# A change to a kernel

A Trainium2 kernel in raw Bass. Each change is traced through the code before it is run; then its result is given, and at the end why.

## The inputs

The reference program's inputs, by name, type and shape:

~~~text
L0_attn_x: float32 [1, 2048, 512]
L0_attn_ln1_g: float32 [512]
L0_attn_ln1_b: float32 [512]
L0_attn_ln2_g: float32 [512]
L0_attn_ln2_b: float32 [512]
L0_attn_tm_g: float32 [512]
L0_attn_tm_b: float32 [512]
L0_attn_time_decay: float32 [512]
L0_attn_time_first: float32 [512]
L0_attn_Wk: float32 [512, 512]
L0_attn_Wv: float32 [512, 512]
L0_attn_Wr: float32 [512, 512]
L0_attn_Wo: float32 [512, 512]
L0_attn_bo: float32 [512]
L0_attn_cm_g: float32 [512]
L0_attn_cm_b: float32 [512]
L0_attn_Wck: float32 [512, 2048]
L0_attn_Wcv: float32 [2048, 512]
L0_attn_Wcr: float32 [512, 512]
L0_ffn_gate_w: float32 [512, 32]
L0_ffn_e_bias: float32 [32]
L0_ffn_Wu: float32 [32, 512, 256]
L0_ffn_Wd: float32 [32, 256, 512]
L0_ffn_Wsu: float32 [512, 1024]
L0_ffn_Wsd: float32 [1024, 512]
~~~

## The kernel

This version passes the check below. Parts that the changes do not touch are left out, as marked.

~~~python
import concourse.bass as bass
from concourse import mybir
from contextlib import ExitStack
F = mybir.dt.float32
R = mybir.dt.float32r
HALF = mybir.dt.float16
I32 = mybir.dt.int32
U32 = mybir.dt.uint32
ALU = mybir.AluOpType
ACT = mybir.ActivationFunctionType
AX = mybir.AxisListType.X
P = 128
T, H = 2048, 512
NT = T // P
BT = 4
NB = NT // BT
BLK = BT * P
C = H // P
# ... lines 19 to 22 left out
E, EI, TOPK, GROUPS = 32, 256, 4, 4
# ... lines 24 to 35 left out
    def __init__(self, engine, sem, base=0):
        self.engine, self.sem, self.base, self.k = engine, sem, base, 0
# ... lines 38 to 45 left out
    engine.nop(nofuse=True)
def program(nc, a, out, scratch):
    ctx = ExitStack()
    sem_names = {}
    def sem(name):
        if name not in sem_names:
            sem_names[name] = ctx.enter_context(nc.semaphore(name))
        return sem_names[name]
    def at(name, shape, dt, kb):
        return nc.alloc_sbuf_tensor_at(name, shape, dt, offset=SBUF0 + int(kb * KB))
    with ctx:
# ... lines 57 to 59 left out
        hT_d = scratch("hT_d", [NB, P, 2, C, BLK])
# ... lines 61 to 64 left out
        open_rows = shx_d[T - BLK:T].rearrange("(n p) (u d) -> p n u d", p=P, u=2)
        spare_rows = [m[T:T + 2 * P].rearrange("(n p) (u d) -> p n u d", p=P, u=2) for m in (res_d, shx_d)]
        ident = at("ident", [P, P], F, 200.5)
        onesq = at("onesq", [P, P], F, 201)
# ... lines 69 to 79 left out
        wck = [[at(f"wck_{s}{q}", [P, C, BLK], R, 32 * n + 8 * q) for q in range(4)] for n, s in enumerate(("hi", "lo"))]
# ... lines 81 to 86 left out
        pv = at("pv", [P, C, H], F, 16)
        tmp0 = at("tmp0", [P, BT, H], F, 24)
# ... lines 89 to 92 left out
        xs = at("xs", [P, C, BLK + 1], F, 186)
        mix = [[at(f"mix_{s}{n}", [P, C, BLK], R, kb) for s, kb in zip(("hi", "lo"), kbs)]
# ... lines 95 to 98 left out
        mx = [at(f"mx{n}", [P, C, BLK], F, kb) for n, kb in enumerate((144, 172.5))]
        raws = {name: at(f"raw_{name}", [P, C, H], F, kb) for name, kb in (
            ("wr", 164.5), ("wcr", 72), ("wcv0", 88), ("wcv1", 88), ("wcv2", 172.5), ("wcv3", 172.5),
            ("wck0", 32), ("wck1", 40), ("wck2", 48), ("wck3", 56))}
        vmb = at("vmb", [P, C, P], F, 160.5)
# ... lines 104 to 106 left out
        tm_g, tm_b, decay, tf_g, om_g, tf_b, dsum, dwb, vm = (at(name, [P, C], F, 184.5 + n / 32) for n, name in enumerate(
            ("tm_g", "tm_b", "decay", "tf_g", "om_g", "tf_b", "dsum", "dwb", "vm")))
# ... lines 109 to 115 left out
        f2 = at("f2", [P, BT, H], F, 120)
        hb = at("hb", [P, BT, H], F, 128)
        xcT = [at(f"xcT_{s}", [P, C, BLK + 1], R, 136 + 8.0625 * n) for n, s in enumerate(("hi", "lo"))]
        rc = at("rc", [P, BT, H], F, 152.5)
        ra = at("ra", [P, 2, BLK], F, 160.5)
        ksp = [at(f"ksp_{s}", [P, 2, BLK], R, 164.5 + 4 * n) for n, s in enumerate(("hi", "lo"))]
        hT = [at(f"hT_{c}", [P, 2, BLK], R, kb) for c, kb in enumerate((172.5, 176.5, 196, 186))]
        gw = [at(f"gw_{s}", [P, C, E], R, 180.5 + 0.5 * n) for n, s in enumerate(("hi", "lo"))]
        gwf = at("gwf", [P, C, E], F, 181.5)
        sgT = at("sgT", [E, BLK], F, 182)
# ... lines 126 to 128 left out
        hT3 = at("hT3", [P, 2, C, BLK], R, 96)
        wsd = [at(f"wsd_{s}", [P, NSI, H], R, 32 + 16 * n) for n, s in enumerate(("hi", "lo"))]
        hTb = at("hTb", [P, 2, 2, C, BLK], R, 64)
# ... lines 132 to 141 left out
        before = at("before", [P, GROUPS, GROUPS], F, 181.5)
# ... lines 143 to 169 left out
        bank = [ctx.enter_context(nc.psum_tensor(f"bank{i}", [P, 512], F)) for i in range(8)]
        block = ctx.enter_context(nc.Block())
        RSQRT_STEPS = 2 + 9
        def rsqrt_of(dve, st, v, y, half, magic, t):
            st.do(nc.vector.tensor_scalar(half, v.bitcast(I32), 1, None, ALU.logical_shift_right))
            st.sync()
            st.do(nc.vector.tensor_scalar(magic, half, -1.0, float(0x5F3759DF), ALU.mult, ALU.add))
            guess = magic.bitcast(F)
            for _ in range(3):
                st.sync()
                st.do(nc.vector.scalar_tensor_tensor(out=t, in0=guess, scalar=-0.5, in1=guess, op0=ALU.mult, op1=ALU.mult))
                st.sync()
                st.do(nc.vector.tensor_tensor(t, t, v, ALU.mult))
                st.sync()
                st.do(nc.vector.scalar_tensor_tensor(out=y, in0=t, scalar=1.5, in1=guess, op0=ALU.add, op1=ALU.mult))
# ... lines 185 to 189 left out
        def stats(dve, st, src, eps):
            for j in range(BT):
                st.do(nc.vector.bn_stats(bns[:, j], src[:, j]))
            st.sync(apart=True)
            for j in range(BT):
                st.do(nc.vector.bn_aggr(bna[:, j], bns[:, j]))
            st.sync()
            st.do(nc.vector.tensor_scalar(nsc[:, 1], bna[:, :, 1], eps, None, ALU.add))
            st.sync()
        SETS = ((0, 1), (2, 3, 4, 5), (6, 7, 8, 9), (10, 11, 12, 13), (14, 15))
# ... lines 200 to 205 stand in the diff
                  **{f"wcv{q}": wcv[q // 2] for q in range(4)}}
        SPLIT_ORDER = ("wr", "wcv0", "wck0", "wcr", "wcv1", "wcv2", "wck1", "wck2", "wck3", "wcv3")
        def split_count(name):
            return SPLIT_ORDER.index(name) + 1
        def raw_loaded(name):
            return ("wcv_raw", 16 * int(name[3]) + 16) if name.startswith("wcv") else (f"{name}_raw", 16)
        def act_hi(act, name):
            hi, lo = SPLITS[name]
            loaded, count = raw_loaded(name)
            act.wait_ge(sem(loaded), count)
            nc.scalar.activation(flat(hi), flat(raws[name]), ACT.Copy).then_inc(sem("whi"), 1)
        def dve_lo(dve, name):
            hi, lo = SPLITS[name]
            dve.wait_ge(sem("whi"), split_count(name))
            nc.vector.tensor_tensor(flat(lo), flat(raws[name]), flat(hi), ALU.subtract).then_inc(sem("wlo"), 1)
        def dve_params(dve, st):
            dve.wait_ge(sem("pt_in"), 16 * 4)
            st.do(nc.vector.tensor_tensor(tf_g[:], tf[:], tm_g[:], ALU.mult))
            st.do(nc.vector.tensor_tensor(tf_b[:], tf[:], tm_b[:], ALU.mult))
            st.sync()
# ... lines 226 to 232 stand in the diff
            n, m = len(cur), len(prev)
            v, y, t = (chain_f[:, k, 0:2 * n + m] for k in range(3))
            for k, tile in enumerate(prev):
                st.do(nc.vector.bn_stats(bns1[:, k], xt(tile)))
            for k, tile in enumerate(cur):
                if tile % 2 == 0:
                    dve.wait_ge(sem(f"part_in{tile // 2}"), 16)
                st.do(nc.vector.bn_stats(bns0[:, k], xt(tile)))
# ... lines 241 to 246 left out
            if cur:
                st.do(nc.vector.tensor_scalar(v[:, 0:n], bna0[:, 0:n, 1], EPS_OUT, None, ALU.add))
                st.do(nc.vector.tensor_scalar(v[:, n:2 * n], bna0[:, 0:n, 1], 1.0 + EPS_IN, EPS_OUT * EPS_IN,
                                              ALU.mult, ALU.add))
            if prev:
                st.do(nc.vector.tensor_scalar(v[:, 2 * n:], bna1[:, 0:m, 1], EPS_IN, None, ALU.add))
            st.sync()
            rsqrt_of(dve, st, v, y, chain_i[:, 0, 0:2 * n + m], chain_i[:, 1, 0:2 * n + m], t)
            if prev:
                first = prev[0]
                nc.vector.tensor_copy(r2[:, first:first + m], y[:, 2 * n:]).then_inc(sem("norm_in"), 1)
                nc.vector.scalar_tensor_tensor(out=nm2[:, first:first + m], in0=bna1[:, 0:m, 0], scalar=-1.0,
                                               in1=y[:, 2 * n:], op0=ALU.mult, op1=ALU.mult).then_inc(sem("norm_in"), 1)
            if middle:
                middle()
            if cur:
# ... lines 263 to 265 left out
                for k, tile in enumerate(cur):
                    st.do(nc.vector.scalar_tensor_tensor(out=xt(tile), in0=xt(tile), scalar=bna0[:, k, 0:1],
                                                         in1=g1b[:, 0], op0=ALU.subtract, op1=ALU.mult))
                st.do(nc.vector.tensor_copy(mean0[:, first:first + n], bna0[:, 0:n, 0]))
                st.do(nc.vector.tensor_copy(rstd0[:, first:first + n], y[:, 0:n]))
                st.sync()
                for k, tile in enumerate(cur):
                    st.do(nc.vector.scalar_tensor_tensor(out=xt(tile), in0=xt(tile), scalar=y[:, n + k:n + k + 1],
                                                         in1=g1b[:, 1], op0=ALU.mult, op1=ALU.add))
                st.sync()
        def dve_mix(dve, b):
            if b >= 2:
# ... lines 278 to 284 stand in the diff
                dve.wait_ge(sem("mix_in"), b * C + C)
                nc.vector.tensor_copy(xs[:, :, 0:1], xs[:, :, BLK:BLK + 1]).then_inc(sem("xs_free"), 1)
        def pool_mix_lo(pool, b):
            hi, lo = mix[b % 2]
            for c in range(C):
                pool.wait_ge(sem("mixhi_in"), b * C + c + 1)
                nc.gpsimd.tensor_tensor(lo[:, c], mx[b % 2][:, c], hi[:, c], ALU.subtract).then_inc(sem("mixlo_in"), 1)
        def stage1_vector(dve):
            st = Steps(dve, sem("s1_dve"))
            for g in range(4):
                dve_set(dve, st, g)
# ... lines 296 to 305 stand in the diff
            dve.wait_ge(sem("wv_in"), 16)
            for c in range(C):
                nc.vector.scalar_tensor_tensor(out=pv[:, c], in0=bank[c][:], scalar=tm_g[:, c:c + 1], in1=wv[:, c],
# ... lines 309 to 319 stand in the diff
            dve.wait_ge(sem("bob_in"), 16)
            nc.vector.tensor_tensor(sbc[:], bank[1][:], bob[:], ALU.add).then_inc(sem("sbc_in"), 1)
            dve.wait_ge(sem("sbc_in"), 1)
            return front
        def act_decay(act, t):
            if t >= 8:
                act.wait_ge(sem("m_done"), t - 7)
            nc.scalar.activation(dec[:, t % 8], tdb[:], ACT.Exp, scale=ages[:, t:t + 1]).then_inc(sem("dec_in"), 1)
        def act_norm(act, g):
            act.wait_ge(sem("norm_in"), 2 * g + 2)
            for t in SETS[g]:
                nc.scalar.activation(xt(t), xt(t), ACT.Identity, bias=nm2[:, t:t + 1],
                                     scale=r2[:, t:t + 1]).then_inc(sem("n1_in"), 1)
# ... lines 333 to 339 stand in the diff
            act.wait_ge(sem("mix_in"), b * C + c + 1)
            nc.scalar.activation(hi[:, c], mx[b % 2][:, c], ACT.Copy).then_inc(sem("mixhi_in"), 1)
        def act_turned(act, b):
            for c in range(C):
                act_shifted(act, b, c)
                if c:
                    act_mix_hi(act, b, c - 1)
            act_mix_hi(act, b, C - 1)
        def act_gate(act, b, j):
            t = b * BT + j
            act.wait_ge(sem("z_in"), t + 1)
            if b == 0:
                act.wait_ge(sem("pv_in"), C)
            if t >= BT + 2:
                act.wait_ge(sem(f"zo_st{t % 2}"), 16 * (t // 2) - 16 * BT // 2)
            nc.scalar.activation(f2[:, j] if b == 0 else zo[t % 2][:], bank[6 + t % 2][:],
                                 ACT.Sigmoid).then_inc(sem("z_free"), 1)
        def stage1_scalar(act):
# ... lines 358 to 367 left out
            for c in range(C):
                nc.scalar.activation(unused[:], ages_row[:], ACT.Exp, scale=decay[:, c:c + 1],
                                     accum_out=dsum[:, c:c + 1]).then_inc(sem("dsum_in"), 1)
                act.wait_ge(sem("dsum_in"), c + 1)
# ... lines 372 to 375 left out
            act_hi(act, "wcv0")
            for t in range(12, NT):
                act_decay(act, t)
            act_norm(act, 3)
            act_turned(act, 0)
            act_norm(act, 4)
            act_hi(act, "wck0")
            act_turned(act, 1)
# ... lines 384 to 412 stand in the diff
                           allow_small_or_imprecise_dtypes=True).then_inc(sem("ages_in"), 1)
            nc.gpsimd.iota(ages_row[:], [[1, T]], base=0, channel_multiplier=0,
                           allow_small_or_imprecise_dtypes=True).then_inc(sem("ages_in"), 1)
            nc.gpsimd.memset(ident[:], 0.0).then_inc(sem("cst"), 1)
            nc.gpsimd.memset(onesq[:], 1.0).then_inc(sem("cst"), 1)
            nc.gpsimd.memset(zrow[:], 0.0).then_inc(sem("cst"), 1)
            pool.wait_ge(sem("cst"), 3)
            nc.gpsimd.affine_select(out=ident[:], in_=ident[:], compare_op=ALU.not_equal, fill=1.0, base=0,
                                    pattern=[[-1, P]], channel_multiplier=1).then_inc(sem("cst"), 1)
            nc.gpsimd.affine_select(out=tri[:], in_=onesq[:], compare_op=ALU.is_gt, fill=0.0, base=0,
                                    pattern=[[1, P]], channel_multiplier=-1).then_inc(sem("cst"), 1)
            for b in range(NB):
                pool_mix_lo(pool, b)
        def pe_decayed(pe, *tiles):
            for t in tiles:
                pe.wait_ge(sem("n1_in"), t + 1)
                pe.wait_ge(sem("dec_in"), t + 1)
                for c in range(C):
                    i = nc.tensor.matmul(bank[c][:], xt(t)[:, c * P:(c + 1) * P], dec[:, t % 8], start=t == 0,
                                         stop=t == NT - 1)
# ... lines 433 to 442 stand in the diff
            hilo = mix[b % 2]
            for j in tiles:
                t = b * BT + j
# ... lines 446 to 451 stand in the diff
            pe.wait_ge(sem("wv_in"), 16)
            pe.wait_ge(sem("pt_in"), 16 * 4)
            for h in range(C):
                for c in range(C):
                    i = nc.tensor.matmul(bank[7][:, h:h + 1], wv[:, c, h * P:(h + 1) * P], tm_b[:, c:c + 1],
                                         start=c == 0, stop=c == C - 1)
            i.then_inc(sem("wb_in"), 1)
        def pe_vmix(pe):
# ... lines 460 to 468 stand in the diff
            for h in range(C):
                i = nc.tensor.matmul(bank[1][:], vmb[:, h], wo[:, h], start=h == 0, stop=h == C - 1)
            i.then_inc(sem("srow_in"), 1)
        def stage1_tensor(pe):
            pe_decayed(pe, 0, 1)
            pe_beta(pe)
            pe_decayed(pe, *range(2, 10))
            pe.wait_ge(sem("cst"), 5)
            pe_turn(pe, 0, 0, 1, 2, 3)
            pe_decayed(pe, *range(10, 14))
            pe_turn(pe, 1, 0, 1, 2, 3)
            pe_decayed(pe, 14, 15)
# ... lines 481 to 499 stand in the diff
                for k, (l, r) in enumerate(parts):
                    i = nc.tensor.matmul(dst, lhs(l, c), rhs(r, c), start=c == 0 and k == 0,
                                         stop=c == n - 1 and k == 2)
            return i
        def vec(name):
            return a[name].partition_broadcast(P)
        x_rows = a["L0_attn_x"][0].rearrange("(b j p) d -> b p j d", j=BT, p=P)
        wck_rows = a["L0_attn_Wck"].rearrange("(c p) (q n) -> q p c n", p=P, q=4)
# ... lines 508 to 511 left out
        def sp_raw(sp, name, rows):
            sp.dma_start(raws[name][:], rows).then_inc(sem(raw_loaded(name)[0]), 16)
        def sp_x(sp, n):
            sp.dma_start((f1_flat if n < 4 else xq[:])[:, 2 * (n % 4):2 * (n % 4) + 2], x_pairs[n]).then_inc(sem(f"part_in{n}"), 16)
        def sp_gate(sp, b, *tiles):
            for j in tiles:
                t = b * BT + j
                sp.wait_ge(sem("z_free"), t + 1)
                sp.dma_start(z_d[t * P:(t + 1) * P], zo[t % 2][:]).then_inc(sem(f"zo_st{t % 2}"), 16)
# ... lines 521 to 528 left out
        def stage1_sync(sp):
# ... lines 530 to 532 left out
            for name, credit in (("u_in", 4), ("h_st", 16), ("kc_free", 2), ("klo_in", 2), ("vc_done", 2),
                                 ("loTH_in", 8), ("ht_st", 16),
# ... lines 535 to 541 left out
            for tile, v in ((tm_g, "tm_g"), (tm_b, "tm_b"), (tf, "time_first"), (decay, "time_decay")):
# ... lines 543 to 554 left out
            sp.dma_start(gwf[:], square("L0_ffn_gate_w")).then_inc(sem("gwf_in"), 16)
            sp.wait_ge(sem("cst"), 5)
            for n in range(2):
                for u in range(2):
                    for rows in spare_rows:
                        sp.dma_start(rows[:, n, u], zrow[:].bitcast(F)).then_inc(sem("spare_st"), 16)
            sp.wait_ge(sem("tr_in"), 2 * C)
            for b in range(2):
                sp.dma_start(f1[:, b], x_rows[b]).then_inc(sem("x2_in"), 16)
            store_wcv(sp, 0)
            sp.wait_ge(sem("wst"), 32)
            sp_raw(sp, "wcv1", wcv_rows[1])
# ... lines 567 to 575 stand in the diff
        TH_AT = 3
        FRONT, TAIL = 4 * BT + 2 * (STATS_STEPS + RSQRT_STEPS) + 3 * BT, STATS_STEPS + RSQRT_STEPS
        def xx(b, j):
            return f1[:, bass.ds(b & 1, 1), j].rearrange("p a d -> p (a d)")
        def dve_front_x(dve, b, x0=tmp):
            st = Steps(dve, sem("front_dve"), b * FRONT - (0 if isinstance(b, int) and b == 0 else BT))
            wait_apart(dve, sem("x2_in"), 32 if isinstance(b, int) else 16 * b + 16)
            if not isinstance(b, int):
                wait_apart(dve, sem("ht_st"), 16 * C * (b - 1) + 16)
                wait_apart(dve, sem("lg_in"), b - 1)
            for j in range(BT):
                st.do(nc.vector.tensor_scalar(x0[:, j], xx(b, j), mean0[:, bass.ds(b * BT + j, 1)],
                                              rstd0[:, bass.ds(b * BT + j, 1)], ALU.subtract, ALU.mult))
            return st
        def dve_front(dve, b, st=None, x0=tmp, before=()):
            if st is None:
                st = dve_front_x(dve, b)
            opening = isinstance(b, int) and b == 0
            if not opening:
                wait_apart(dve, sem("zl_in"), 16 * b)
            for j in range(BT):
                if opening:
                    dve.wait_ge(sem("z_free"), j + 1)
                st.do(nc.vector.tensor_tensor(f2[:, j], f2[:, j], sbc[:], ALU.mult))
            st.sync()
            for j in range(BT):
                st.do(nc.vector.tensor_tensor(f2[:, j], f2[:, j], x0[:, j], ALU.add))
            st.sync()
            if not opening:
                for j in range(BT):
                    st.do(nc.vector.tensor_tensor(xx(b, j), xx(b, j), f2[:, j], ALU.add))
            to = tmp0 if opening else f2
            for n in (0, 2):
                src = f2 if n == 0 else to
# ... lines 610 to 613 left out
                for j in range(BT):
                    st.do(nc.vector.scalar_tensor_tensor(out=to[:, j], in0=src[:, j], scalar=bna[:, j, 0:1],
                                                         in1=g2b[:, n], op0=ALU.subtract, op1=ALU.mult))
                st.sync()
                for j in range(BT):
                    i = nc.vector.scalar_tensor_tensor(out=to[:, j], in0=to[:, j], scalar=nsc[:, 2, j:j + 1],
                                                       in1=g2b[:, n + 1], op0=ALU.mult, op1=ALU.add)
                    st.do(i) if n == 0 else i.then_inc(sem("xc_in"), 1)
                if n == 0:
# ... lines 623 to 632 stand in the diff
            dve.wait_ge(sem("h_st"), 16 * b + 16)
            for j in range(BT):
                nc.vector.tensor_tensor(hb[:, j], rc[:, j], bank[j][:], ALU.mult).then_inc(sem("u_in"), 1)
        def dve_tail_b(dve, b):
            st = Steps(dve, sem("tail_dve"), b * TAIL)
            dve.wait_ge(sem("u_in"), 4 + b * BT + BT)
            for j in range(BT):
                nc.vector.tensor_tensor(xx(b, j), xx(b, j), hb[:, j], ALU.add).then_inc(sem("xp_in"), 1)
            wait_apart(dve, sem("xp_in"), b * BT + BT)
            stats(dve, st, f1[:, bass.ds(b & 1, 1)].rearrange("p a j d -> p (a j) d"), EPS_OUT)
            rsqrt(dve, st, nsc[:, 1], nsc[:, 2])
            for j in range(BT):
                nc.vector.tensor_scalar(hb[:, j], xx(b, j), bna[:, j, 0:1], nsc[:, 2, j:j + 1],
                                        ALU.subtract, ALU.mult).then_inc(sem("h_in"), 1)
            dve.wait_ge(sem("h_in"), b * BT + BT)
            assert st.k == TAIL, (st.k, TAIL)
        def dve_lo_h(dve, b):
            for c in range(C):
                dve.wait_ge(sem("hiTH_in"), b * C + c + 1)
                nc.vector.tensor_tensor(hT[c][:, 1], bank[6 + c % 2][:], hT[c][:, 0],
                                        ALU.subtract).then_inc(sem("loTH_in"), 1)
        def stage2_vector(dve, front):
# ... lines 655 to 665 stand in the diff
                nc.vector.tensor_tensor(xx(0, j), xx(0, j), f2[:, j], ALU.add).then_inc(sem("sum0_in"), 1)
            dve.wait_ge(sem("sum0_in"), BT)
            for name in ("wcv2", "wck1", "wck2", "wck3"):
                dve_lo(dve, name)
            dve_front(dve, 1, before=(lambda: dve_lo(dve, "wcv3"), lambda: None))
            dve.wait_ge(sem("wst"), 32 * 4)
            with dve.Fori(1, NB - 1) as b:
                dve_lo_xc(dve, b)
                dve_tail_a(dve, b - 1)
# ... lines 675 to 677 left out
            dve_lo_xc(dve, NB - 1)
# ... lines 679 to 684 left out
            lo3(dve, nc.vector, ORDER3[3])
            dve_lo_h(dve, NB - 1)
        def act_hi_xc(act, b, first=False):
            act.wait_ge(sem("trT_in"), b * C + 1)
            if first:
                act.wait_ge(sem("carry2"), 2)
            else:
                for s in range(2):
                    nc.scalar.activation(xcT[s][:, :, 0:1], xcT[s][:, :, BLK:BLK + 1], ACT.Copy).then_inc(sem("carry2"), 1)
# ... lines 694 to 700 stand in the diff
                act.wait_ge(sem("rcp_in"), b * BT + j + 1)
                nc.scalar.activation(rc[:, j], bank[6 + j % 2][:], ACT.Sigmoid).then_inc(sem("rc_in"), 1)
        def act_inner(act, n, i, router=None, kc=4):
            act.wait_ge(sem("kc_in"), n + 1)
            act.wait_ge(sem("klo_in"), n + 1)
            nc.scalar.activation(ra[:, i % 2], bank[kc + i % 2][:], ACT.Relu).then_inc(sem("kc_free"), 1)
            act.wait_ge(sem("kc_free"), n + 3)
            nc.scalar.activation(ra[:, i % 2], ra[:, i % 2], ACT.Square).then_inc(sem("sq"), 1)
            if router is not None:
# ... lines 710 to 712 left out
            nc.scalar.activation(ksp[0][:, i % 2], ra[:, i % 2], ACT.Copy).then_inc(sem("khi_in"), 1)
        def act_hi_h(act, b, c):
            act.wait_ge(sem("trH_in"), b * C + c + 1)
            act.wait_ge(sem("ht_st"), 16 * C * b + 16)
            nc.scalar.activation(hT[c][:, 0], bank[6 + c % 2][:], ACT.Copy).then_inc(sem("hiTH_in"), 1)
# ... lines 718 to 722 left out
                act.wait_ge(sem("lg_in"), b + 1)
                nc.scalar.activation(sgT[:], bank[5][0:E], ACT.Sigmoid).then_inc(sem("sg_in"), 1)
        def act_router_behind(act, b, i):
            if i == TH_AT:
                act_hi_h(act, b, 2)
                act_hi_h(act, b, 3)
            if i == TH_AT + 2:
                wait_apart(act, sem("tsc_in"), b + 1)
                nc.scalar.activation(scores[:, bass.ds(b * BT, BT)].rearrange("p j e -> p (j e)"), bank[6][:, 0:BT * E],
# ... lines 732 to 738 stand in the diff
            for i in range(NCI):
                act_inner(act, b * NCI + i, i, None if first else b - 1)
                if first and i in EARLY:
                    act_hi(act, EARLY[i])
# ... lines 743 to 750 stand in the diff
                act_block2(act, b)
            act_block2(act, NB - 1, last=True)
        def pool_inner(pool, n, i):
            pool.wait_ge(sem("khi_in"), n + 1)
            nc.gpsimd.tensor_tensor(ksp[1][:, i % 2], ra[:, i % 2], ksp[0][:, i % 2],
                                    ALU.subtract).then_inc(sem("klo_in"), 1)
        def stage2_gpsimd(pool):
            with pool.Fori(0, NB) as b:
# ... lines 759 to 764 left out
        def pe_inner_down(pe, n, i, last, rhs, to=0):
            pe.wait_ge(sem("klo_in"), n + 3)
            for j in range(BT):
                for k, (l, r) in enumerate(((0, 0), (0, 1), (1, 0))):
                    m = nc.tensor.matmul(bank[to + j][:], ksp[l][:, i % 2, j * P:(j + 1) * P], rhs(r),
                                         start=i == 0 and k == 0, stop=i == last and k == 2)
                if to and i == last:
                    m.then_inc(sem("sum3"), 1)
            if not (to and i == last):
                m.then_inc(sem("vc_done"), 1)
        def pe_logits(pe, b, c):
            pe.wait_ge(sem("loTH_in"), 8 + b * C + c + 1)
            for k, (l, r) in enumerate(((0, 0), (0, 1), (1, 0))):
                m = nc.tensor.matmul(bank[5][0:E], gw[l][:, c], hT[c][:, r], start=c == 0 and k == 0,
# ... lines 779 to 781 left out
        def pe_turn_norm(pe, b, c):
            if c >= 2:
                pe.wait_ge(sem("loTH_in"), 8 + b * C + c - 1)
            for j in range(BT):
                m = nc.tensor.transpose(bank[6 + c % 2][:, j * P:(j + 1) * P], hb[:, j, c * P:(c + 1) * P], ident[:])
# ... lines 787 to 804 left out
                pe_turn_norm(pe, b, 2)
                pe_logits(pe, b, 1)
                pe_turn_norm(pe, b, 3)
            if router and i == TH_AT + 2:
                pe_scores(pe, b)
        def pe_scores(pe, b):
            wait_apart(pe, sem("sg_in"), b + 1)
            for j in range(BT):
# ... lines 813 to 832 stand in the diff
                if i == 0:
                    pe.wait_ge(sem("u_in"), b * BT + 4)
                pe.wait_ge(sem(f"vr_in{i % 4}"), 64 * b + 16 * (i // 4) + 16)
                pe_inner_down(pe, b * NCI + i, i, NCI - 1, lambda s: vring[:, i % 4, s * H:(s + 1) * H])
            def up(i):
                if first and i and i % 4 == 0:
                    pe.wait_ge(sem("wlo"), split_count(f"wck{i // 4}"))
                pe_inner_up(pe, b * NCI + i, i % 4, [m[i // 4] for m in wck], lambda s, c: xcT[s][:, c, 0:BLK])
            for i in range(NCI):
                pe_inner(pe, b - 1, i, b * NCI + i, up, down, not first, b * BT + BT)
            for i in (NCI - 2, NCI - 1):
                if not last:
                    c = 2 * (i - NCI + 2)
                    pe_turn_xc(pe, b + 1, c)
# ... lines 847 to 855 stand in the diff
            with pe.Fori(1, NB - 1) as b:
                pe_block2(pe, b)
            pe_block2(pe, NB - 1, last=True)
        hT_rows = hT_d.rearrange("b p s c t -> b c p s t")
        def sp_tail2(sp, b):
            wait_apart(sp, sem("xp_in"), b * BT + BT)
            sp.dma_start(xp_rows[bass.ds(b, 1)].rearrange("a p j d -> p (a j) d"),
                         f1[:, bass.ds(b & 1, 1)].rearrange("p a j d -> p (a j) d")).then_inc(sem("xp_st"), 16)
            wait_apart(sp, sem("h_in"), b * BT + BT)
            sp.dma_start(h_rows[bass.ds(b, 1)].rearrange("a p j d -> p (a j) d"), hb[:]).then_inc(sem("h_st"), 16)
        def sp_hT(sp, b):
            for c in range(C):
                wait_apart(sp, sem("loTH_in"), 8 + b * C + c + 1)
                sp.dma_start(hT_rows[bass.ds(b, 1), c].rearrange("a p s t -> p (a s) t"),
                             hT[c][:].bitcast(F)).then_inc(sem("ht_st"), 16)
        def sp_block2(sp, b, first=False, last=False):
# ... lines 872 to 878 left out
            if not last:
# ... lines 880 to 882 left out
                sp.dma_start(f2[:], z_rows[bass.ds(b + 1, 1)].rearrange("a p j d -> p (a j) d")).then_inc(sem("zl_in"), 16)
# ... lines 884 to 930 left out
        def pe_counts(pe):
# ... lines 932 to 934 left out
            nc.tensor.matmul(bank[7][:], onesq[:], sel, start=True, stop=True).then_inc(sem("cnt_in"), 1)
# ... lines 936 to 951 left out
        def act_hi3(act, *parts):
            for which, k in parts:
# ... lines 954 to 956 left out
                nc.scalar.activation(dst, src, ACT.Copy).then_inc(sem("w3hi"), 1)
# ... lines 958 to 963 left out
        def act_block3(act, b, router=False):
# ... lines 965 to 974 left out
            for j in range(BT):
                nc.scalar.activation(so[:, j], bank[j][:], ACT.Copy).then_inc(sem("sh_in"), 1)
# ... lines 977 to 993 left out
        def pool_block3(pool, b, first=False, last=False):
# ... lines 995 to 1075 left out
        def routing_vector(dve):
# ... lines 1077 to 1088 left out
            tt(sfc, sc, ebias[:].unsqueeze(1).to_broadcast([P, NT, E]), ALU.add)
# ... lines 1090 to 1101 left out
            tt(gs, hi[:, :, 0].rearrange("p (n g) -> p n g", g=GROUPS), lo[:, :, 0].rearrange("p (n g) -> p n g", g=GROUPS), ALU.add)
# ... lines 1103 to 1109 left out
            tt(eq4, eq4, before[:].unsqueeze(1).to_broadcast(shape4), ALU.mult)
            tt(gt4, gt4, eq4, ALU.add)
            gm = small[:, 1].rearrange("p (n g) -> p n g", g=GROUPS)
            run(v.tensor_reduce(gm, gt4, AX, ALU.add))
            run(v.tensor_scalar(gm, gm, 1.5, None, ALU.is_lt))
            tt(g8, g8, small[:, 1].unsqueeze(2).to_broadcast([P, NT * GROUPS, 8]), ALU.mult)
# ... lines 1116 to 1122 left out
            ones_row = onesq[:, 0:1].to_broadcast([P, NT * E])
            run(v.tensor_tensor_scan(flat(wc), ones_row, flat(wb), 0.0, ALU.mult, ALU.add))
# ... lines 1125 to 1127 left out
            run(v.tensor_reduce(room, wa, AX, ALU.add))
            tt(room, small[:, 3, 0:NT], room, ALU.subtract)
            run(v.tensor_scalar(room, room, float(TOPK), None, ALU.add))
            tt(wc, wc, per_tile(room), ALU.is_le)
            tt(wb, wb, wc, ALU.mult)
            st.do(v.tensor_tensor(sel, wa, wb, ALU.add))
            st.sync()
            v.tensor_scalar(small[:, 4, 0:1], small[:, 3, 0:1], 1.0, None, ALU.mult).then_inc(sem("sel_in"), 1)
            tt(wa, sc, sel, ALU.mult)
            den = small[:, 5, 0:NT]
            run(v.tensor_reduce(den, wa, AX, ALU.add))
            run(v.tensor_scalar(den, den, 1e-20, None, ALU.add))
            run(v.reciprocal(den, den))
            tt(wa, wa, per_tile(den), ALU.mult)
            v.tensor_scalar(share[:], wa, ROUTE_SCALE, None, ALU.mult).then_inc(sem("share_in"), 1)
            run(v.tensor_tensor_scan(flat(wb), ones_row, flat(sel), 0.0, ALU.mult, ALU.add))
            tt(wb, wb, per_tile(four[:]), ALU.subtract)
            tt(wb, wb, sel, ALU.mult)
# ... lines 1146 to 1149 left out
            for n in range(1, NT):
                tt(wc[:, n], wc[:, n - 1], wd[:, n - 1], ALU.add)
            cnt = small[:, 6, 0:E]
            tiles_of = small[:, 6, E:2 * E]
            tt(cnt, wc[:, NT - 1], wd[:, NT - 1], ALU.add)
            run(v.tensor_scalar(cnt, cnt, float(P - 1), None, ALU.add))
# ... lines 1156 to 1160 left out
            run(v.tensor_tensor_scan(ends, onesq[:, 0:E], tiles_of, 0.0, ALU.mult, ALU.add))
            tt(first, ends, tiles_of, ALU.subtract)
            run(v.tensor_scalar(first, first, float(P), None, ALU.mult))
            run(v.tensor_copy(ends_i[:], ends))
            tt(flat(wc), flat(wc), bank[6][:], ALU.add)
            tt(wc, wc, first.unsqueeze(1).to_broadcast([P, NT, E]), ALU.add)
            slot_f = small[:, 0]
            for k in range(TOPK):
                run(v.scalar_tensor_tensor(out=wd, in0=wb, scalar=float(k + 1), in1=wc, op0=ALU.is_equal, op1=ALU.mult))
                run(v.tensor_reduce(slot_f[:, k * NT:(k + 1) * NT], wd, AX, ALU.add))
# ... lines 1171 to 1177 left out
            for k in range(TOPK):
# ... lines 1179 to 1186 left out
                v.tensor_tensor(hot_q[:, k % 2], hot_f[:], token[:].unsqueeze(2).to_broadcast(shape_q),
                                ALU.mult).then_inc(sem("hot_in"), 1)
                dve.wait_ge(sem("hot_in"), k + 1)
            for m in range(SLOT_TILES // E):
# ... lines 1191 to 1193 left out
                run(v.tensor_reduce(small[:, 3 + m // 2, (m % 2) * E:(m % 2) * E + E], cmp4[:], AX, ALU.add))
# ... lines 1195 to 1206 left out
            run(v.tensor_scalar(whole, whole, float(GROUP_MUL), float(-GROUP_MUL), ALU.mult, ALU.add))
# ... lines 1208 to 1213 left out
            run(v.scalar_tensor_tensor(out=row, in0=filled, scalar=0.0, in1=spare[:], op0=ALU.is_equal, op1=ALU.mult))
            run(v.scalar_tensor_tensor(out=row, in0=filled, scalar=-1.0, in1=row, op0=ALU.add, op1=ALU.add))
# ... lines 1216 to 1226 left out
        def owners(engine, g, n=GROUP):
# ... lines 1228 to 1247 left out
        def down3(pe, i):
            pe_inner_down(pe, N4 + i, i, NSI - 1, lambda s: wsd[s][:, i], to=2)
        def stage4_tensor(pe):
            def tin(i, t, u):
# ... lines 1252 to 1254 left out
                for c in range(C):
                    m = nc.tensor.transpose(bank[u][:, c * P:(c + 1) * P], xg[s][:, c * P:(c + 1) * P], ident[:])
# ... lines 1257 to 1265 left out
            def turn(g, u):
                pe.wait_ge(sem("s4"), g + 1)
                pe.wait_ge(sem("al4"), g + 1)
                for c in range(EI // P):
                    m = nc.tensor.transpose(bank[4 + u][:, c * P:(c + 1) * P], a4[:, u, c * P:(c + 1) * P], ident[:])
# ... lines 1271 to 1313 left out
        def stage4_scalar(act):
            def x_in(g, u):
                act.wait_ge(sem("t4"), g + 1)
                act.wait_ge(sem("u4"), g + 1)
                nc.scalar.activation(xT4[:, u], bank[u][:], ACT.Copy).then_inc(sem("xt4"), 1)
# ... lines 1319 to 1322 left out
            def a_hi(g, u):
                act.wait_ge(sem("at4"), g + 3)
                act.wait_ge(sem("d4"), g + 1)
                nc.scalar.activation(aT4[:, u, 0], bank[4 + u][:, 0:EI], ACT.Copy).then_inc(sem("ah4"), 1)
            def w_hi(g, u, e):
                act.wait_ge(sem("d4"), g + 1)
                wait_apart(act, sem("win"), e + 1)
                nc.scalar.activation(wds[:, u, 0], slot_of(wd8, e), ACT.Copy).then_inc(sem("wh4"), 1)
            def take_y(i, t, u, e, first=False):
# ... lines 1332 to 1335 left out
                nc.scalar.activation(yo[:, t % YRING], bank[6 + u][:], ACT.Copy,
# ... lines 1337 to 1373 left out
        def stage4_vector(dve):
            def square4(g, u):
                dve.wait_ge(sem("r4"), g + 3)
                nc.vector.tensor_tensor(a4[:, u], a4[:, u], a4[:, u], ALU.mult).then_inc(sem("s4"), 1)
# ... lines 1378 to 1417 left out
        def stage4_gpsimd(pool):
            def add_rows(i, k, row):
# ... lines 1420 to 1422 left out
                if not isinstance(g, int) or g > 1:
                    wait_apart(pool, sem(f"y_st{u}"), (g - u) * 8)
                pool.indirect_dma_start(out=(res_d, shx_d)[u], out_offset=bass.IndirectOffsetOnAxis(ap=row.bitcast(U32), axis=0),
                                        in_=yo[:, k % YRING], in_offset=None, compute_op=ALU.add).then_inc(sem(f"y_st{u}"), 16)
# ... lines 1427 to 1478 left out
        part_rows = lambda m: m[0:T - BLK].rearrange("(p n r) d -> p n (r d)", p=P, n=PARTS)
        rest_rows = lambda m: m[T - BLK:T].rearrange("(j p) d -> p j d", p=P)
        def stage5_sync(sp):
            passes = passes_of(sp)
            for u, rows in enumerate((res_d, shx_d)):
                wait_apart(sp, sem(f"y_st{u}"), 8 * GROUP * passes + 8 * GROUP)
                for n in range(PARTS):
                    sp.dma_start(last[u][:, n], part_rows(rows)[:, n]).then_inc(sem(f"part_in{n}"), 16)
                sp.dma_start(rest[u][:], rest_rows(rows)).then_inc(sem(f"part_in{PARTS}"), 16)
# ... lines 1488 to 1494 left out
        def stage5_vector(dve):
            for n in range(PARTS):
                dve.wait_ge(sem(f"part_in{n}"), 16 + 32)
                nc.vector.tensor_tensor(last[0][:, n], last[0][:, n], last[1][:, n], ALU.add).then_inc(sem("o5"), 1)
            dve.wait_ge(sem(f"part_in{PARTS}"), 16 + 32)
            nc.vector.tensor_tensor(rest[0][:], rest[0][:], rest[1][:], ALU.add).then_inc(sem("o5"), 1)
            dve.wait_ge(sem("o5"), PARTS + 1)
            for j in range(BT):
                dve.wait_ge(sem("sum3"), j + 1)
                nc.vector.tensor_tensor(rest[0][:, j], rest[0][:, j], bank[2 + j][:], ALU.add).then_inc(sem("o5"), 1)
# ... lines 1505 to 1559 left out
~~~

## The check

Each version is built for the chip and then run in the instruction-level simulator with its race detector on. The run must end, and the outputs must be finite and agree with the reference within bounds. A version can fail by a data race, a semaphore race, a deadlock, NaN or inf, wrong values, a read of memory that it has not written, or a refusal by the build. The simulator fills memory that was never written with NaN and refuses most reads of bytes that still belong to an earlier tile.

## Change 1, to the kernel above

~~~diff
--- before.py
+++ after.py
@@ -200,6 +200,7 @@
         f1_flat = f1[:].rearrange("p a j d -> p (a j) d")
         def xt(t):
             return f1_flat[:, t] if t < 8 else xq[:, t - 8]
+        TURNED = ((4, 5, 6, 7), (4, 5, 6, 7), (4, 5, 2, 3), (4, 5, 2, 3))
         def flat(m):
             return m[:].rearrange("p c n -> p (c n)")
         SPLITS = {"wr": wr, "wcr": wcr, **{f"wck{q}": [wck[0][q], wck[1][q]] for q in range(4)},
@@ -226,7 +227,10 @@
             st.do(nc.vector.tensor_tensor(om_g[:], tm_g[:], tf_g[:], ALU.subtract))
             st.do(nc.vector.tensor_copy(xs[:, :, 0:1], tf_b[:].unsqueeze(2)))
             st.sync()
-            nc.vector.tensor_copy(dwb[:], tf_b[:]).then_inc(sem("xs_free"), 1)
+            nc.vector.tensor_copy(vm[:], tf_b[:]).then_inc(sem("xs_free"), 1)
+            dve.wait_ge(sem("wb_in"), 1)
+            dve.wait_ge(sem("dsum_in"), C)
+            nc.vector.tensor_tensor(dwb[:], bank[7][:, 0:C], dsum[:], ALU.mult).then_inc(sem("dwb_in"), 1)
         def dve_set(dve, st, g, middle=None):
             cur = SETS[g] if g < len(SETS) else ()
             prev = SETS[g - 1] if g else ()
@@ -278,7 +282,7 @@
                 dve.wait_ge(sem("z_in"), (b - 1) * BT)
             for c in range(C):
                 dve.wait_ge(sem("xs_in"), b * C + c + 1)
-                nc.vector.scalar_tensor_tensor(out=mx[b % 2][:, c], in0=bank[4 + c % 2][:],
+                nc.vector.scalar_tensor_tensor(out=mx[b % 2][:, c], in0=bank[TURNED[b][c]][:],
                                                scalar=tf_g[:, c:c + 1], in1=xs[:, c, 0:BLK],
                                                op0=ALU.mult, op1=ALU.add).then_inc(sem("mix_in"), 1)
             if b + 1 < NB:
@@ -296,10 +300,6 @@
             dve_set(dve, st, 4, middle=lambda: (dve_params(dve, st), dve_mix(dve, 0)))
             dve_set(dve, st, 5)
             dve_lo(dve, "wr")
-            dve.wait_ge(sem("wb_in"), 1)
-            dve.wait_ge(sem("dsum_in"), C)
-            dve.wait_ge(sem("xs_free"), 2)
-            nc.vector.tensor_tensor(dwb[:], bank[7][:, 0:C], dsum[:], ALU.mult).then_inc(sem("dwb_in"), 1)
             dve_mix(dve, 1)
             dve_lo(dve, "wcv0")
             dve.wait_ge(sem("m_done"), NT)
@@ -309,11 +309,10 @@
                                                op0=ALU.mult, op1=ALU.mult).then_inc(sem("pv_in"), 1)
             dve_lo(dve, "wck0")
             dve.wait_ge(sem("dwb_in"), 1)
-            dve.wait_ge(sem("vm_in"), 1)
-            nc.vector.tensor_tensor(vm[:], bank[0][:, 0:C], dwb[:], ALU.add).then_inc(sem("vmc"), 1)
-            dve.wait_ge(sem("vmc"), 1)
             for c in range(C):
-                nc.vector.tensor_scalar(vmb[:, c], onesq[:], vm[:, c:c + 1], None, ALU.mult).then_inc(sem("vmb_in"), 1)
+                dve.wait_ge(sem("vm_in"), c + 1)
+                nc.vector.tensor_scalar(vmb[:, c], bank[c][:, 0:P], dwb[:, c:c + 1], None,
+                                        ALU.add).then_inc(sem("vmb_in"), 1)
             front = dve_front_x(dve, 0, tmp0)
             dve_lo(dve, "wcr")
             dve.wait_ge(sem("srow_in"), 1)
@@ -333,7 +332,7 @@
         def act_shifted(act, b, c):
             act.wait_ge(sem("xs_free"), b + 1)
             act.wait_ge(sem("tr_in"), b * C + c + 1)
-            nc.scalar.activation(xs[:, c, 1:BLK + 1], bank[4 + c % 2][:], ACT.Identity, bias=tm_b[:, c:c + 1],
+            nc.scalar.activation(xs[:, c, 1:BLK + 1], bank[TURNED[b][c]][:], ACT.Identity, bias=tm_b[:, c:c + 1],
                                  scale=om_g[:, c:c + 1]).then_inc(sem("xs_in"), 1)
         def act_mix_hi(act, b, c):
             hi, lo = mix[b % 2]
@@ -384,29 +383,33 @@
             act_hi(act, "wcr")
             for j in range(BT):
                 act_gate(act, 0, j)
-            act_shifted(act, 2, 0)
-            act_shifted(act, 2, 1)
+            for c in range(C):
+                act_shifted(act, 2, c)
+            act_mix_hi(act, 2, 0)
+            act_mix_hi(act, 2, 1)
+            act_gate(act, 1, 0)
+            act_mix_hi(act, 2, 2)
+            act_mix_hi(act, 2, 3)
+            act_gate(act, 1, 1)
             act_hi(act, "wcv1")
-            act_mix_hi(act, 2, 0)
-            act_gate(act, 1, 0)
-            act_mix_hi(act, 2, 1)
-            for c in (2, 3):
-                act_shifted(act, 2, c)
-                act_mix_hi(act, 2, c)
-            for j in range(1, BT):
-                act_gate(act, 1, j)
-            act_shifted(act, 3, 0)
-            act_shifted(act, 3, 1)
+            act_gate(act, 1, 2)
+            act_gate(act, 1, 3)
+            for c in range(C):
+                act_shifted(act, 3, c)
             act_gate(act, 2, 0)
-            act_gate(act, 2, 1)
             act_mix_hi(act, 3, 0)
             act_mix_hi(act, 3, 1)
-            for c in (2, 3):
-                act_shifted(act, 3, c)
-                act_mix_hi(act, 3, c)
+            act_gate(act, 2, 1)
+            act_mix_hi(act, 3, 2)
+            act_mix_hi(act, 3, 3)
             for j in (2, 3):
                 act_gate(act, 2, j)
-            for j in range(BT):
+            for j in (0, 1):
+                act_gate(act, 3, j)
+            act.wait_ge(sem("gwf_in"), 16)
+            nc.scalar.activation(gw[0][:], gwf[:], ACT.Copy).then_inc(sem("gwhi"), 1)
+            act_hi_xc(act, 0, first=True)
+            for j in (2, 3):
                 act_gate(act, 3, j)
         def stage1_gpsimd(pool):
             nc.gpsimd.iota(ages[:], [[-P, NT]], base=T - 1, channel_multiplier=-1,
@@ -433,10 +436,14 @@
                 i.then_inc(sem("m_done"), 1)
         def pe_turn(pe, b, *chunks):
             for c in chunks:
-                if b * C + c >= 2:
-                    pe.wait_ge(sem("mix_in"), b * C + c - 1)
+                if b and TURNED[b][c] != TURNED[b - 1][c]:
+                    pe.wait_ge(sem("pv_in"), C)
+                elif b:
+                    pe.wait_ge(sem("mix_in"), (b - 1) * C + c + 1)
+                elif c == 3:
+                    pe.wait_ge(sem("dwb_in"), 1)
                 for j in range(BT):
-                    i = nc.tensor.transpose(bank[4 + c % 2][:, j * P:(j + 1) * P],
+                    i = nc.tensor.transpose(bank[TURNED[b][c]][:, j * P:(j + 1) * P],
                                             xt(b * BT + j)[:, c * P:(c + 1) * P], ident[:])
                 i.then_inc(sem("tr_in"), 1)
         def pe_gate(pe, b, *tiles):
@@ -446,6 +453,8 @@
                 pe.wait_ge(sem("mixlo_in"), b * C + C)
                 if t >= 2:
                     pe.wait_ge(sem("z_free"), t - 1)
+                else:
+                    pe.wait_ge(sem("mix_in"), C + 3 + t)
                 split_product(bank[6 + t % 2][:], lambda s, c: hilo[s][:, c, j * P:(j + 1) * P],
                               lambda s, c: wr[s][:, c], C).then_inc(sem("z_in"), 1)
         def pe_beta(pe):
@@ -460,9 +469,9 @@
             pe.wait_ge(sem("pv_in"), C)
             for h in range(C):
                 for c in range(C):
-                    i = nc.tensor.matmul(bank[0][:, h:h + 1], pv[:, c, h * P:(h + 1) * P], onesq[:, 0:1],
+                    i = nc.tensor.matmul(bank[h][:, 0:P], pv[:, c, h * P:(h + 1) * P], onesq[:],
                                          start=c == 0, stop=c == C - 1)
-            i.then_inc(sem("vm_in"), 1)
+                i.then_inc(sem("vm_in"), 1)
         def pe_row(pe):
             pe.wait_ge(sem("vmb_in"), C)
             pe.wait_ge(sem("wo_in"), 16)
@@ -481,19 +490,18 @@
             pe.wait_ge(sem("wlo"), split_count("wr"))
             pe_gate(pe, 0, 0)
             pe_vmix(pe)
-            pe.wait_ge(sem("dwb_in"), 1)
             pe_gate(pe, 0, 1)
             pe_row(pe)
             pe_gate(pe, 0, 2, 3)
-            pe_turn(pe, 2, 0, 1)
-            pe_gate(pe, 1, 0)
-            pe_turn(pe, 2, 2, 3)
-            pe_gate(pe, 1, 1, 2, 3)
-            pe_turn(pe, 3, 0, 1)
-            pe_gate(pe, 2, 0, 1)
-            pe_turn(pe, 3, 2, 3)
-            pe_gate(pe, 2, 2, 3)
-            pe_gate(pe, 3, 0, 1, 2, 3)
+            pe_turn(pe, 2, 0, 1, 2, 3)
+            pe_gate(pe, 1, 0, 1, 2, 3)
+            pe_turn(pe, 3, 0, 1, 2, 3)
+            pe_gate(pe, 2, 0, 1, 2, 3)
+            pe_gate(pe, 3, 0, 1)
+            pe.wait_ge(sem("mix_in"), NB * C)
+            for c in range(C):
+                pe_turn_xc(pe, 0, c)
+            pe_gate(pe, 3, 2, 3)
         def split_product(dst, lhs, rhs, n):
             parts = [(0, 0), (0, 1), (1, 0)]
             for c in range(n):
@@ -567,9 +575,10 @@
             sp_gate(sp, 1, 0, 1, 2, 3)
             sp_gate(sp, 2, 0, 1, 2, 3)
             sp.wait_ge(sem("tr_in"), NB * C)
+            sp_gate(sp, 3, 0, 1)
             for q in (2, 3):
                 sp_raw(sp, f"wck{q}", wck_rows[q])
-            sp_gate(sp, 3, 0, 1, 2, 3)
+            sp_gate(sp, 3, 2, 3)
             store_wcv(sp, 1)
             sp.wait_ge(sem("z_in"), NT)
             sp_raw(sp, "wcv2", wcv_rows[2])
@@ -623,10 +632,10 @@
                     st.sync()
             dve.wait_ge(sem("xc_in"), b * BT + BT)
             assert st.k == FRONT - (BT if opening else 0), (st.k, FRONT)
-        def dve_lo_xc(dve, b):
+        def dve_lo_xc(dve, b, first=False):
             for c in range(C):
                 dve.wait_ge(sem("hiT_in"), b * C + c + 1)
-                nc.vector.tensor_tensor(xcT[1][:, c, 1:BLK + 1], bank[6 + c % 2][:], xcT[0][:, c, 1:BLK + 1],
+                nc.vector.tensor_tensor(xcT[1][:, c, 1:BLK + 1], bank[TURNED[-1][c] if first else 6 + c % 2][:], xcT[0][:, c, 1:BLK + 1],
                                         ALU.subtract).then_inc(sem("loT_in"), 1)
         def dve_tail_a(dve, b):
             dve.wait_ge(sem("vc_done"), 2 + NCI * (b + 1))
@@ -655,11 +664,11 @@
             dve.wait_ge(sem("par2_in"), 16 * 4)
             dve_front(dve, 0, front, tmp0, before=(
                 lambda: dve_mix(dve, 2), lambda: dve_mix(dve, 3)))
-            dve_lo(dve, "wcv1")
-            dve.wait_ge(sem("z_in"), NB * BT)
+            dve.wait_ge(sem("z_in"), (NB - 1) * BT)
             for s in range(2):
                 nc.vector.memset(xcT[s][:, :, 0:1].bitcast(F), 0.0).then_inc(sem("carry2"), 1)
-            dve_lo_xc(dve, 0)
+            dve_lo(dve, "wcv1")
+            dve_lo_xc(dve, 0, first=True)
             dve.wait_ge(sem("gwhi"), 1)
             nc.vector.tensor_tensor(gw[1][:], gwf[:], gw[0][:], ALU.subtract).then_inc(sem("gwlo"), 1)
             for j in range(BT):
@@ -694,7 +703,7 @@
                 act.wait_ge(sem("carry2"), 2 + 2 * b)
             for c in range(C):
                 act.wait_ge(sem("trT_in"), b * C + c + 1)
-                nc.scalar.activation(xcT[0][:, c, 1:BLK + 1], bank[6 + c % 2][:], ACT.Copy).then_inc(sem("hiT_in"), 1)
+                nc.scalar.activation(xcT[0][:, c, 1:BLK + 1], bank[TURNED[-1][c] if first else 6 + c % 2][:], ACT.Copy).then_inc(sem("hiT_in"), 1)
         def act_rc(act, b):
             act.wait_ge(sem("u_in"), b * BT + 4)
             for j in range(BT):
@@ -732,7 +741,8 @@
                                      ACT.Copy).then_inc(sem("sc_in"), 1)
         EARLY = {0: "wcv2", 1: "wck1", 2: "wck2", 3: "wck3", 5: "wcv3"}
         def act_block2(act, b, first=False, last=False):
-            act_hi_xc(act, b, first)
+            if not first:
+                act_hi_xc(act, b)
             act_rc(act, b)
             if first:
                 gates_stored(act)
@@ -743,8 +753,6 @@
                 if not first:
                     act_router_behind(act, b - 1, i)
         def stage2_scalar(act):
-            act.wait_ge(sem("gwf_in"), 16)
-            nc.scalar.activation(gw[0][:], gwf[:], ACT.Copy).then_inc(sem("gwhi"), 1)
             act_block2(act, 0, first=True)
             act.wait_ge(sem("wst"), 32 * 4)
             with act.Fori(1, NB - 1) as b:
@@ -813,20 +821,25 @@
                 m = nc.tensor.transpose(bank[6][:, j * E:(j + 1) * E], sgT[:, j * P:(j + 1) * P], ident[0:E, 0:E])
             m.then_inc(sem("tsc_in"), 1)
         def pe_turn_xc(pe, b, c):
-            rows = tmp0 if isinstance(b, int) and b == 0 else f2
+            opening = isinstance(b, int) and b == 0
+            rows = tmp0 if opening else f2
+            to = bank[TURNED[-1][c] if opening else 6 + c % 2]
             if c == 0:
                 pe.wait_ge(sem("xc_in"), b * BT + BT)
-                pe.wait_ge(sem("loTH_in"), 4 + b * C)
-            if c >= 2:
+                if not opening:
+                    pe.wait_ge(sem("loTH_in"), 4 + b * C)
+            if c >= 2 and not opening:
                 pe.wait_ge(sem("loT_in"), b * C + c - 1)
             for j in range(BT):
-                m = nc.tensor.transpose(bank[6 + c % 2][:, j * P:(j + 1) * P], rows[:, j, c * P:(c + 1) * P], ident[:])
+                m = nc.tensor.transpose(to[:, j * P:(j + 1) * P], rows[:, j, c * P:(c + 1) * P], ident[:])
             m.then_inc(sem("trT_in"), 1)
         def pe_block2(pe, b, first=False, last=False):
             pe.wait_ge(sem("loT_in"), b * C + C)
             for j in range(BT):
                 if j >= 2:
                     pe.wait_ge(sem("rc_in"), b * BT + j - 1)
+                elif first:
+                    pe.wait_ge(sem("z_free"), NT - 1 + j)
                 split_product(bank[6 + j % 2][:], lambda s, c: xcT[s][:, c, 1 + j * P:1 + (j + 1) * P],
                               lambda s, c: wcr[s][:, c], C).then_inc(sem("rcp_in"), 1)
             def down(i):
@@ -847,9 +860,6 @@
                     pe_turn_xc(pe, b + 1, c + 1)
                 down(i)
         def stage2_tensor(pe):
-            pe.wait_ge(sem("z_free"), NT)
-            for c in range(C):
-                pe_turn_xc(pe, 0, c)
             pe.wait_ge(sem("wlo"), max(split_count("wcr"), split_count("wck0")))
             pe_block2(pe, 0, first=True)
             pe.wait_ge(sem("gwlo"), 1)
~~~

### Trace

1. Hunks in order.
- `TURNED`: bank table; blocks 0,1 use banks 4-7, blocks 2,3 use 4,5,2,3.
- `dve_params`: dummy copy goes to `vm`; the `dwb` product (bank 7, `wb_in`, `dsum_in`, `dwb_in`) moves here.
- `dve_mix`, `act_shifted`: read `bank[TURNED[b][c]]`.
- `stage1_vector`: old `dwb` block and three waits removed; `vmb[:, c]` from `bank[c][:, 0:P]` behind `vm_in >= c+1`.
- `stage1_scalar`: reordered; `gw[0]` copy and `act_hi_xc(0)` move in.
- `pe_turn`: new waits on `pv_in`, `mix_in`, `dwb_in`.
- `pe_gate`: t<2 waits `mix_in >= C+3+t`.
- `pe_vmix`: banks 0-3, width P, one `vm_in` per h.
- `stage1_tensor`: `dwb_in` wait dropped; `pe_turn_xc(0)` moves before gates (3,2),(3,3).
- `stage1_sync`: `sp_gate(3,0,1)` before the `wck2/3` loads.
- `dve_lo_xc`, `act_hi_xc`, `pe_turn_xc`: block 0 uses banks 4,5,2,3.
- `stage2_vector`: `z_in` wait 16 becomes 12; `dve_lo("wcv1")` after the memsets.
- `pe_block2`: `z_free >= NT-1+j`; `stage2_tensor` loses `z_free >= NT`.

2. Bank 7 for `dwb`. `pe_beta` writes it and raises `wb_in`; DVE reads after `wb_in >= 1`; turn (0,3) overwrites after `dwb_in >= 1`. Is there a cycle? `dve_params` runs inside `dve_set(4)` after `norm_in` for set 3, needs `dsum_in >= 4`, which ACT raises before `act_norm(3)`. PE's turn (0,3) stands before `pe_decayed(10..13)`, on which neither depends. No cycle. The later `dwb` reader keeps `dve.wait_ge(sem("dwb_in"), 1)`.

3. Turns and mixes. b=1: equal banks, chunk c waits `mix_in >= c+1`, i.e. mix (0,c), which itself waited `xs_in` from ACT's read. b=2: c=0,1 wait `mix_in` 5, 6; c=2,3 (banks 2,3) wait `pv_in >= 4`. b=3: `mix_in` 9..12. Gate t=0 (bank 6) waits 7 = mix (1,2); t=1 (bank 7) waits 8 = mix (1,3). `dve_mix(1)` stands before `m_done` on DVE, and turn 1 precedes `pe_decayed(14,15)`. These counts match their readers.

4. Banks 2,3 have a new reader. `pe_vmix` writes `bank[h][:, 0:P]` after `pv_in >= C`; DVE reads `bank[2]`, `bank[3]` for `vmb`. Turn (2,2) waits only `pv_in`. Does it overwrite before those reads? `pe_row` comes earlier on PE with `pe.wait_ge(sem("vmb_in"), C)`, and it also covers its own write of bank 1. Each vmix group finishes before the next bank starts, with `start=c == 0`. Every column of `bank[h][:, 0:P]` holds the old `vm` sum, so `vmb` is unchanged in value. One PSUM input, SBUF pointer scalar: legal.

5. ACT/PE/DVE order, blocks 2,3. PE: gates 0, turn 2, gates 1, turn 3, gates 2. ACT: shifted (2,*) needs `xs_free >= 3` (params 1, mix 0, mix 1). `dve_mix(2)` waits `z_in >= 4`, met by gates 0. Gate t=6 waits `z_free >= 5`, ACT gate (1,0), after mix_hi (2,1), needing `mix_in >= 10` from `dve_mix(2)` in `dve_front(0)`, which needs `z_free` 1..4 only. `dve_mix(3)` waits `z_in >= 8` and shifted (3,*); turn 3 waits `mix_in` up to 12. `act_hi("wcv1")` needs the raw load behind `wst >= 32`, which needs `dve_lo("wcv0")`, early. The chain is acyclic as printed.

6. `act_gate` against `zo_st`: t=12 needs `zo_st0 >= 64`, stores t=4,6,8,10; t=14 needs 80, store t=12; t=15 needs store t=13. SP issues `sp_gate(3,0,1)` after `tr_in >= 16`, all reachable.

7. The moved opening turn. PE waits `mix_in >= 16` then `xc_in >= 4`; banks 4,5,2,3 were last read by mix (3,*). `act_hi_xc(0)` waits `trT_in`, `carry2 >= 2`; DVE memsets need `z_in >= 12`, raised before. `dve_lo("wcv1")` needs `whi >= 5`: ACT order wr, wcv0, wck0, wcr, wcv1. Gate (3,2) waits `z_free >= 13`, gate (3,0) on ACT, earlier. `pe_block2` j=0 bank 6 waits 15 (gate t=14), j=1 waits 16 (t=15). Later writes to banks 4,5,2,3 follow `loT_in >= 4`, after `hiT_in`. The dropped `loT_in` wait is unneeded with four distinct banks.

8. SBUF aliasing of writes that now come earlier. `xcT[0]` spans 136 to 144.0625 KiB per partition (4×513×4 = 8208 B); `xcT[1]` spans 144.0625 to 152.125. `mx[0]` spans 144 to 152. `mx[0]` is used by blocks 0 and 2; last readers are `act_mix_hi(2,*)` and `pool_mix_lo(2)`. Gates 2 wait `mixlo_in >= 12`, and `z_in >= 12` follows gate (2,3). So the memsets after `z_in >= 12`, and ACT's copy after `carry2`, are ordered behind `mx[0]`. The value 12 fits this exactly. The offsets of `mix[0]`, `mix[1]` are in lines left out; `mix[1]` is still read by gates (3,2),(3,3) while `xcT` is written, and no printed line places it there.

9. `gw[0]` at 180.5 to 181 KiB ([C,E] four bytes = 512 B). Before, it was written after ACT gate (3,3). Now after gate (3,1). Printed neighbours: `mx[1]` 172.5 to 180.5, ending exactly at `gw[0]`; `gwf` 181.5; no overlap. `gw[1]` on DVE: formerly behind `z_in >= 16`; now behind `hiT_in >= 4` and `gwhi`. It spans 181 to 181.5, free of printed stage-1 tensors.

10. The DVE lost `z_in >= 16`; what follows it? `xx(0, j) += f2` touches `f1`, `f2`, both settled earlier by `xc_in`. `dve_lo("wcv2")` waits `whi >= 6`, raised in `act_block2` after ACT gate (3,3) and `act_rc`, which follows `z_free >= 16` on PE. So `wcv2`, `wck1-3` splits stay behind all gates. `dve_lo("wcv1")` ran before the `z_in` wait already. `act_hi("wcv1")` moves later, not earlier.

11. SP: `wck2`, `wck3` raw loads at 48 and 56 KiB now go behind `z_free >= 14`, later than before. `store_wcv(sp, 1)` follows `sp_gate(3,2,3)`, needing `z_free >= 16`; ACT reaches it after `act_hi_xc(0)`, which needs `carry2` only, raised before `dve_lo("wcv1")`. No stall.

12. Same-engine neighbours on DVE. The dummy copy writes `vm`, a distinct slot, so no double write of `dwb`; the removed `xs_free >= 2` guarded that double write. `xs_free` increments behind `st.sync()`, as before. `vmc` has no remaining printed wait. The removed `dwb_in` wait before gate (0,1) is covered through turn (0,3).

13. ACT and DVE on one bank: `dve_mix` reads after `xs_in`, `dve_lo_xc` after `hiT_in`, per chunk. In block 0, ACT's read of chunk c and DVE's of c-1 lie in different banks. DVE's bank 7 read precedes turn (0,3) and thus shifted (0,3). The Trainium skill, "PSUM — Partial Sum Buffer", says two engines on one bank and quadrant collide even on reads; none overlaps here. ACT's shifted (b,c) rewrites `xs[:, c]` behind `xs_free >= b+1`, which follows `mix_in >= b*C`.

14. ACT `act_mix_hi(2,*)` rewrites `mix[0]` hi after `mix_in`, behind `z_in >= 4`; block 3 behind `z_in >= 8`. `mx` rewrite follows pool reads through gates' `mixlo_in`. Ordered.

15. Weighing: every new bank use has a matching count, and no cycle was found. The riskiest access is the early write of `xcT` over `mx[0]`, closed by `dve.wait_ge(sem("z_in"), (NB - 1) * BT)`; next is turn (2,2) into bank 2, closed by `vmb_in >= C` in `pe_row`. The remaining risk is a data race with unprinted offsets. The version is expected to pass.

Verdict before the run: it passes the check (chance of passing: 70 in 100).

### Result

The version passed the check. It also gave the right result on a Trainium2 chip.

## Why change 1 passed

A near version failed with a data race:

~~~text
PsumBankConflict: PSUM bank conflict (core 0): DVE READ(bank0) and the earlier PE WRITE(bank0) both use PSUM bank 0, partitions 0-31, and nothing orders them: the earlier instruction is PE instruction #138 and engine DVE is only synchronized with PE instructions through #128.
Prior Instruction I-6241 :  PE Matmult out=[dt.float32@bank0_set+384:[[512, 128], [1, 128]]] in=[dt.float32@onesq_50_set:[[128, 128], [1, 128]], dt.float32@pv_77_set+896:[[2048, 128], [1, 128]]] start_tensor_calc=False stop_tensor_calc=False tile_size=(128, 128) tile_position=(0, 0) 
[cut]
~~~

From that version to this one:

~~~diff
--- before.py
+++ after.py
@@ -312,5 +312,5 @@
             for c in range(C):
                 dve.wait_ge(sem("vm_in"), c + 1)
-                nc.vector.tensor_scalar(vmb[:, c], bank[0][:, c * P:(c + 1) * P], dwb[:, c:c + 1], None,
+                nc.vector.tensor_scalar(vmb[:, c], bank[c][:, 0:P], dwb[:, c:c + 1], None,
                                         ALU.add).then_inc(sem("vmb_in"), 1)
             front = dve_front_x(dve, 0, tmp0)
@@ -470,5 +470,5 @@
             for h in range(C):
                 for c in range(C):
-                    i = nc.tensor.matmul(bank[0][:, h * P:(h + 1) * P], pv[:, c, h * P:(h + 1) * P], onesq[:],
+                    i = nc.tensor.matmul(bank[h][:, 0:P], pv[:, c, h * P:(h + 1) * P], onesq[:],
                                          start=c == 0, stop=c == C - 1)
                 i.then_inc(sem("vm_in"), 1)
~~~

The easiest place to break is the new per-group hand-off of `vm_in`. The increment moved inside the `h` loop of `pe_vmix`, and DVE starts reading after `dve.wait_ge(sem("vm_in"), c + 1)`, while PE is still writing groups c+1 onward. This holds because group h writes `bank[h][:, 0:P]` and DVE reads `bank[c][:, 0:P]`: the read of a finished group and the writes of later groups lie in different banks.

The near version packed all four groups into bank 0, at columns `h * P:(h + 1) * P`. The message names a PE matmul with `out=[dt.float32@bank0_set+384` (384 = 3·128, group h=3; `pv_77_set+896` = 512+384, its c=1 step) against a DVE read of bank 0. DVE is synchronized only through #128 and the matmul is #138. The DVE instruction is cut from the message; the count points to the `vmb` read for c=0: #138 is step 13 of the 16 matmuls counted from 0, so at one instruction per matmul #128 is step 3, the last of group 0, which raises `vm_in` to 1.

The deciding rule comes from the Trainium skill, "PSUM — Partial Sum Buffer": two engines on one bank and quadrant collide even at disjoint columns, so guarding goes by bank, not by address. The message agrees. The near version on a chip: not run.

Reuse of banks 0-3 is closed by `pv_in >= C` before `pe_vmix` and by `vmb_in >= C` in `pe_row`, ahead of turn 2.

The trace in hindsight. The forecast was right. Steps 4 and 13 carried it: step 4 noted the separate banks and the `vmb_in >= C` guard, and step 13 cited the bank rule. Neither tested the `vm_in >= c+1` read against PE's later groups, the hazard the near version shows, and step 15 did not rank it. Two steps hold a false detail, and neither changes the outcome. Step 8 gives wrong ends: 8208 B is about 8.016 KiB, so `xcT[0]` ends near 144.016 and `xcT[1]` near 152.078 KiB, not at 144.0625 and 152.125; both still overlap `mx[0]`. Step 11 says `act_hi_xc(0)` needs `carry2` only, but it also waits on `trT_in`, as step 7 states. Steps 8 and 9 rested on left-out offsets (`mix`, other stage-1 tensors), step 2 on the left-out lines ahead of the `dsum` loop, and step 5 on the unprinted `before` calls and `store_wcv`. The simulator pass settles these doubts for the check, and the chip run gave the right result.

To carry over. When a PE semaphore moves from once after all groups to once per group, so that a reader starts early, check that each group read lies in a different PSUM bank (or quadrant) from the groups still being written; disjoint columns of one bank are not enough.
